# A change to a kernel

A Trainium2 kernel in raw Bass. Each change is traced through the code before it is run; then its result is given, and at the end why.

## The inputs

From the reference program:

~~~python
kernel_name = 'mk_adj_resnorm_d4_adj_r2_aa1e63'
~~~

The reference program's inputs, by name, type and shape:

~~~text
x: float32 [2048, 256]
adj: float32 [2048, 2048]
L0_gnn_W: float32 [8, 256, 32]
L0_gnn_b: float32 [8, 32]
L1_gnn_W: float32 [256, 1024]
L1_gnn_a: float32 [4, 512, 1]
L2_gnn_W1: float32 [512, 256]
L2_gnn_b1: float32 [256]
L2_gnn_W2: float32 [512, 256]
L2_gnn_b2: float32 [256]
L3_gnn_W: float32 [256, 256]
~~~

## The kernel

This version passes the check below. Parts that the changes do not touch are left out, as marked.

~~~python
import math
from contextlib import ExitStack
import concourse.bass as bass
from concourse import mybir
def graph_stack(nc, x_in, adj_in, w0_in, b0_in, w1_in, a_in, w2a_in, b1_in, w2b_in, b2_in, w3_in, out):
    F32, F16, BF16 = mybir.dt.float32, mybir.dt.float16, mybir.dt.bfloat16
    ALU, ACT, AX = mybir.AluOpType, mybir.ActivationFunctionType, mybir.AxisListType
    P = 128
    N, D = x_in.shape
    T = N // P
    H, A2 = a_in.shape[0], a_in.shape[1]
    K2 = D // P
    KI = 2 * K2 * P
    R = 4
    CH = R * P
    PAIRS = (N // CH) * (H // 2)
    STEPS = PAIRS * T
    PW = D + 2
    WS = 64.0
    LCAP = 6 * math.log(2.0)
    SLOPE = 0.01
    EPS = 1e-5
    AHEAD = 3
    NL = 16
    LW = N // (NL // 2)
    JH = T // 2
    ctx = ExitStack()
    with ctx:
        def sb(name, shape, dt):
            return ctx.enter_context(nc.sbuf_tensor(name, shape, dt))
        def sem(name):
            return ctx.enter_context(nc.semaphore(name))
# ... lines 33 to 37 left out
        w2a = sb("w2a", [P, 2, K2, 2 * D], F16)
        w2b = sb("w2b", [P, 2, K2, 2 * D], F16)
# ... lines 40 to 53 left out
        bias0 = total[:, R - 1, :]
# ... lines 55 to 59 left out
        wa = sb("wa", [P, K2, 2, H], F32)
        was = sb("was", [P, 2, K2, 2, H], F16)
# ... lines 62 to 71 left out
        ps = ctx.enter_context(nc.psum_tensor("ps", [P, 8, 512], F32))
        s_dram = nc.dram_tensor("s_scratch", [H, N], F32, kind="Internal").ap()
        def part(base, words, dt, text, **kw):
            v = base[:, words[0]:words[1]]
            if dt is not F32:
                v = v.bitcast(dt)
            return v.rearrange(text, **kw) if text else v
        PSET = T * 2 * PW // 2
# ... lines 80 to 82 left out
        STAGES = 4
        SW = JH * LW
        stage = part(arena, (PSET, PSET + STAGES * SW), F32, "p (s w) -> p s w", s=STAGES)
        w1f = part(arena, (PSET + STAGES * SW, PSET + STAGES * SW + K2 * H * D), F32, "p (k h f) -> p k h f", k=K2, h=H)
        o = PSET + STAGES * SW + K2 * H * D
        abc = part(arena, (o, o + H * A2), F32, "p (h s f) -> p h s f", h=H, s=2)
        VW = T * H * PW // 2
# ... lines 90 to 93 left out
        w3f = part(a_flat, (R * D + K2 * D, R * D + 2 * K2 * D), F32, "p (k f) -> p k f", k=K2)
        r_flat = rho[:, :, :, :].rearrange("p a b c -> p (a b c)")
        w2af = part(r_flat, (0, 4 * D), F32, "p (s k f) -> p k s f", s=2, k=K2)
        w2bf = part(r_flat, (4 * D, 8 * D), F32, "p (s k f) -> p k s f", s=2, k=K2)
        srow = r_flat[0:H, :]
        prod = ring_e[:, :, :].rearrange("p a (h f) -> p (a h) f", f=D)
# ... lines 100 to 103 left out
        ld_w0, ld_w3, ld_w1, ld_w2a, ld_w2b, ld_a, ld_b, ld_b12 = (sem(n) for n in (
            "ld_w0", "ld_w3", "ld_w1", "ld_w2a", "ld_w2b", "ld_a", "ld_b", "ld_b12"))
# ... lines 106 to 108 left out
        s_prod, s_wa, s_wah, s_was = sem("s_prod"), sem("s_wa"), sem("s_wah"), sem("s_was")
        s_xb = sem("s_xb")
        s_hi, s_lo = sem("s_hi"), sem("s_lo")
# ... lines 112 to 128 left out
        s_out = sem("s_out")
        def tiles(eng, lo, hi, body):
            t = lo
            while t % R and t < hi:
                body(t, t % R)
                t += 1
            if hi - t > R:
                with eng.Fori(t // R, hi // R) as r:
                    for u in range(R):
                        body(r * R + u, u)
            else:
                for u in range(t, hi):
                    body(u, u % R)
        def pairs(eng, body, after):
            body(0, 0)
            with eng.Fori(0, PAIRS // 2 - 1) as c:
                body(c * 2 + 1, 1)
                body(c * 2 + 2, 0)
            body(PAIRS - 1, 1)
            after(PAIRS - 1)
        at = bass.ds
        block = ctx.enter_context(nc.Block())
        @block.sync
        def _(sp):
            xr = x_in.rearrange("(t p) d -> p t d", p=P)
            for r in range(R):
                sp.dma_start(x[:, r * R:(r + 1) * R, :], xr[:, r * R:(r + 1) * R, :]).then_inc(ld_x[r], 16)
            adj_n = adj_in.rearrange("c h p w -> (c h) p w")
            for s in range(STAGES):
                sp.dma_start(stage[:, s, :], adj_n[s]).then_inc(ld_adj[s], 16)
            with sp.Fori(1, NL // STAGES) as r:
                for s in range(STAGES):
                    sp.wait_ge(s_cast, r * STAGES + (s - STAGES + 1))
                    sp.dma_start(stage[:, s, :], adj_n[at(r * STAGES + s, 1)].rearrange("a p w -> p (a w)"))\
                      .then_inc(ld_adj[s], 16)
            sp.wait_ge(s_ph, 2 * T)
            sp.dma_start(s_dram, srow).then_inc(s_srow, 16)
            sp.wait_ge(s_srow, 16)
            def load_rho(chunk, b):
                for hh in range(2):
                    sp.dma_start(rho[:, b, hh, :], s_dram[2 * b + hh:2 * b + hh + 1, at(chunk * CH, CH)]
                                 .partition_broadcast(P)).then_inc(ld_rho[b], 16)
            load_rho(0, 0)
            load_rho(0, 1)
            with sp.Fori(1, N // CH) as c:
                for b in range(2):
                    sp.wait_ge(s_a, c * (2 * T) + (b - 1) * T)
                    load_rho(c, b)
            def store(t, u):
                sp.wait_ge(s_norm, t + (3 * T + 1))
                sp.dma_start(out.rearrange("(t p) d -> t p d", p=P)[at(t, 1)].rearrange("a p d -> p (a d)"),
                             x[:, at(t, 1), :].rearrange("p a d -> p (a d)")).then_inc(s_out, 16)
            tiles(sp, 0, T, store)
            sp.wait_ge(s_out, 16 * T)
        prep_w = {0: w0, 2: w2a, 3: w2b, 4: w3}
        def tile_of(buf, t):
            return buf[:, at(t, 1), :].rearrange("p a f -> p (a f)")
        @block.scalar
        def _(act):
            act.dma_start(w0f, w0_in.rearrange("(k p) h e -> p k (h e)", p=P)).then_inc(ld_w0, 16)
            act.dma_start(bias0, b0_in.rearrange("(a n) -> a n", a=1).partition_broadcast(P)).then_inc(ld_b, 16)
            act.dma_start(w1f, w1_in.rearrange("(k p) (h f) -> p k h f", p=P, h=H)).then_inc(ld_w1, 16)
            act.dma_start(abc.rearrange("p h s f -> p (h s f)"),
                          a_in.rearrange("h f a -> (f a) h").rearrange("f h -> h f").rearrange("(b h) f -> b (h f)", b=1)
                          .partition_broadcast(P)).then_inc(ld_a, 16)
            act.dma_start(part(r_flat, (0, 4 * D), F32, "p (c f) -> p c f", c=4),
                          w2a_in.rearrange("(c p) f -> p c f", p=P)).then_inc(ld_w2a, 16)
            act.dma_start(part(r_flat, (4 * D, 8 * D), F32, "p (c f) -> p c f", c=4),
                          w2b_in.rearrange("(c p) f -> p c f", p=P)).then_inc(ld_w2b, 16)
            act.dma_start(w3f, w3_in.rearrange("(k p) f -> p k f", p=P)).then_inc(ld_w3, 16)
            act.wait_ge(ld_w0, 16)
            nc.scalar.activation(w0[:, 0, :, :], w0f, ACT.Copy, scale=WS).then_inc(s_wh, 1)
            def split_hi(k, t, u, src, ready):
                ready(act)
                if not (k == 0 and isinstance(t, int) and t < R):
                    act.wait_ge(s_t, t + (k * T - R + 1))
                nc.scalar.activation(xs[:, u, 0, :], tile_of(src, t), ACT.Copy).then_inc(s_hi, 1)
            def take_t(k, t, u):
                act.wait_ge(s_t, t + (k * T + 1))
                nc.scalar.activation(tile_of(xt, t), tbank[u % 2], ACT.Copy).then_inc(s_xt, 1)
            def take_p(k, t, u):
                act.wait_ge(s_w, t + (k * T + 1))
                b = ps[:, 6 + u % 2, :]
                if k == 1:
                    nc.scalar.activation(srow[:, at(t * P, P)], b[0:H, P:2 * P], ACT.Copy, scale=1 / WS)\
                      .then_inc(s_ph, 1)
                    return
                dst = pset[k % 2][:, at(t, 1), 0, 0:D].rearrange("p a f -> p (a f)")
                src = b[:, D:2 * D] if k in (2, 3) else b[:, 0:D]
                nc.scalar.activation(dst, src, ACT.Copy, scale=disw[:, at(t, 1)] if k == 4 else 1 / WS)\
                  .then_inc(s_ph, 1)
            def joint(k, src, ready):
                for t in range(AHEAD):
                    split_hi(k, t, t, src, lambda e: ready(e, t))
                for t in range(1 + AHEAD - 1, T + AHEAD + 1):
                    if t < T:
                        split_hi(k, t, t % R, src, lambda e: ready(e, t))
                    if t - AHEAD < T:
                        take_t(k, t - AHEAD, (t - AHEAD) % R)
                    if t - AHEAD > 0:
                        take_p(k, t - AHEAD - 1, (t - AHEAD - 1) % R)
            def lagged(k, src, ready):
                for t in range(R):
                    split_hi(k, t, t, src, lambda e: ready(e, t))
                def one(t, u):
                    take_t(k, t - R, u)
                    take_p(k, t - R, u)
                    split_hi(k, t, u, src, lambda e: ready(e, t))
                tiles(act, R, T, one)
                for t in range(T - R, T):
                    take_t(k, t, t % R)
                    take_p(k, t, t % R)
            joint(0, x, lambda e, t: e.wait_ge(ld_x[t // R], 16))
            act.wait_ge(s_w, T)
            for n, bi in enumerate((b1_in, b2_in)):
                act.dma_start(b12[:, n, :], bi.rearrange("(a n) -> a n", a=1).partition_broadcast(P)).then_inc(ld_b12, 16)
            act.wait_ge(s_wa, 2 * K2)
            nc.scalar.activation(was[:, 0], wa[:, :, :, :], ACT.Copy, scale=WS).then_inc(s_wah, 1)
            for buf, src, s in ((w2a, w2af, ld_w2a), (w2b, w2bf, ld_w2b)):
                act.wait_ge(s, 16)
                nc.scalar.activation(buf[:, 0, :, :].rearrange("p k (s f) -> p k s f", s=2), src, ACT.Copy, scale=WS)\
                  .then_inc(s_wh, 1)
            act.wait_ge(ld_w1, 16)
            nc.scalar.activation(w1[:, 0, :, :], w1f.rearrange("p k h f -> p k (h f)"), ACT.Copy, scale=WS).then_inc(s_wh, 1)
            act.wait_ge(ld_w3, 16)
            nc.scalar.activation(w3[:, 0, :, :], w3f, ACT.Copy, scale=WS).then_inc(s_wh, 1)
            act.wait_ge(s_wl, 3)
            lagged(1, x, lambda e, t: e.wait_ge(s_norm, t + 1))
            act.wait_ge(s_bias, 2)
            for h in range(H):
                nc.scalar.activation(bet[:, h, :], dall[:, :, h], ACT.Exp, scale=SLOPE, bias=bias_b[:, h:h + 1])\
                  .then_inc(s_gb, 1)
            for h in range(H):
                nc.scalar.activation(gam[:, h, :], dall[:, :, h], ACT.Exp, scale=1 - SLOPE, bias=bias_g[:, h:h + 1])\
                  .then_inc(s_gb, 1)
            def rho_exp(p, b):
                chunk16 = p // 2 if isinstance(p, int) else None
                act.wait_ge(ld_rho[b], 32 * (chunk16 + 1) if chunk16 is not None else (p + (2 - b)) * 16)
                if isinstance(p, int) and p < 2:
                    pass
                for hh in range(2):
                    h = 2 * b + hh
                    ins = nc.scalar.activation(rho[:, b, hh, :], rho[:, b, hh, :], ACT.Exp, scale=-(1 - SLOPE),
                                               bias=bias_g[:, h:h + 1])
                ins.then_inc(s_rx, 1)
            act.wait_ge(s_bw, 1)
            def value_hi(t, u):
                for half in range(2):
                    act.wait_ge(s_ht, t * 2 + (half + 1))
                    for hh in range(2):
                        h = 2 * half + hh
                        ins = nc.scalar.activation(
                            val[0][:, at(t, 1), h, 0:D].rearrange("p a f -> p (a f)"),
                            ps[:, 2 * u + half, hh * D:(hh + 1) * D], ACT.Copy, scale=betw[:, h, at(t, 1)])
                    ins.then_inc(s_yh, 1)
            tiles(act, 0, T - R, value_hi)
            rho_exp(0, 0)
            def exp_adj(p, q, jt):
                chunk = (p - q) // 2 if isinstance(p, int) else None
                n = p * T + jt
                if not isinstance(n, int) or n >= 2:
                    act.wait_ge(s_a, n - 1)
                col = chunk * CH if chunk is not None else (p - q) * (CH // 2)
                nc.scalar.activation(ring_e[:, jt % 2, :], adj[:, jt, at(col, CH)], ACT.Exp).then_inc(s_e, 1)
            def att_hi(p, jt):
                act.wait_ge(s_a, p * T + (jt + 1))
                if jt > 3:
                    act.wait_ge(s_mm, p * (T - 1) + (jt - 3))
                elif isinstance(p, int) and p == 0:
                    act.wait_ge(s_ht, 2 * R * (jt + 1))
                elif jt == 3:
                    act.wait_ge(s_z, p * (2 * R))
                else:
                    act.wait_ge(s_mm, p * (T - 1) + (jt - 2))
                nc.scalar.activation(ring_hl[:, jt % 4, 0], ring_a[:, jt % 2], ACT.Copy).then_inc(s_ah, 1)
            exp_adj(0, 0, 0)
            exp_adj(0, 0, 1)
            att_hi(0, 0)
            tiles(act, T - R, T, value_hi)
            def pair(p, q):
                for jt in range(T):
                    if isinstance(p, int) and p == 0 and jt < 2:
                        continue
                    exp_adj(p, q, jt)
                    if jt > 0:
                        att_hi(p, jt - 1)
                    elif not isinstance(p, int) or p > 0:
                        att_hi(p - 1, T - 1)
                    if jt == 8 and not (isinstance(p, int) and p == PAIRS - 1):
                        rho_exp(p + 1, 1 - q)
# ... lines 319 to 325 left out
        def _(pe):
            def transpose(k, t, u):
                pe.wait_ge(s_lo, t + (k * T + 1))
                if not (isinstance(t, int) and k == 0 and t < 2):
                    pe.wait_ge(s_xt, t + (k * T - 1))
                for c in range(2 * K2):
                    ins = nc.tensor.transpose(tbank[u % 2][:, c * P:(c + 1) * P],
                                              xs[:, u, c // K2, (c % K2) * P:(c % K2 + 1) * P], ident[:, :])
                ins.then_inc(s_t, 1)
            TERMS = [(0, 0), (0, 1), (1, 0)]
            def project(k, t, u):
                pe.wait_ge(s_xt, t + (k * T + 1))
                if not (isinstance(t, int) and k == 0 and t < 2):
                    pe.wait_ge(s_c, t + (k * T - 1))
                if k == 2 and isinstance(t, int) and t < 2:
                    pe.wait_ge(s_ev, 2 * R * (PAIRS - 1) + 7 + t)
                xtt = tile_of(xt, t)
                bank = ps[:, 6 + u % 2, :]
                def xpart(a, kk):
                    return xtt[:, (a * K2 + kk) * P:(a * K2 + kk + 1) * P]
                steps = [(a, b, kk) for kk in range(K2) for a, b in TERMS]
                if k == 1:
                    for n, (a, b, kk) in enumerate(steps):
                        nc.tensor.matmul(bank[:, 0:H], xpart(a, kk), was[:, b, kk, 1, :],
                                         start=(n == 0), stop=(n == len(steps) - 1))
                    for n, (a, b, kk) in enumerate(steps):
                        ins = nc.tensor.matmul(bank[0:H, P:2 * P], was[:, b, kk, 0, :], xpart(a, kk),
                                               start=(n == 0), stop=(n == len(steps) - 1))
                    ins.then_inc(s_w, 1)
                    return
                w = prep_w[k]
                width = w.shape[3]
                for n, (a, b, kk) in enumerate(steps):
                    ins = nc.tensor.matmul(bank[:, 0:width], xpart(a, kk), w[:, b, kk, :],
                                           start=(n == 0), stop=(n == len(steps) - 1))
                ins.then_inc(s_w, 1)
            def agg_step(a, k, it, bank, j, done):
                width = D + 1 if a == 0 else D
                pp = pset[k % 2]
                lhs = adj[:, j, at(it * P, P)]
                nc.tensor.matmul(ps[:, bank, 0:width], lhs, pp[:, j, 0, 0:width], start=(j == 0), stop=False)
                ins = nc.tensor.matmul(ps[:, bank, 0:D], lhs, pp[:, j, 1, 0:D], start=False, stop=(j == T - 1))
                if done:
                    ins.then_inc(s_acc, 1)
            def group0(a, k, js):
                for j in js:
                    pe.wait_ge(s_c, k * T + j + 1)
                    for it in range(R):
                        if j == 0 and a > 0:
                            pe.wait_ge(s_sum, (a - 1) * T + T - R + it + 1)
                        agg_step(a, k, it, it, j, j == T - 1)
            def joint(k, a, before_agg):
                transpose(k, 0, 0)
                for t in range(T):
                    if t + 1 < T:
                        transpose(k, t + 1, (t + 1) % R)
                    project(k, t, t % R)
                    if t == T // 2:
                        before_agg()
                    if t >= T // 2:
                        j0 = 2 * (t - T // 2)
                        group0(a, k, [j for j in (j0 - 1, j0) if j >= 0])
                group0(a, k, [T - 1])
            def rest(a, knext, ready):
                k = (0, 2, 3, 4)[a]
                def one(t, u):
                    ready(t, u)
                    pe.wait_ge(s_sum, t + (a * T - R + 1))
                    for j in range(T):
                        if j == T // 2 + 2 and knext is not None:
                            transpose(knext, t - R, u)
                        agg_step(a, k, t, u, j, j == T - 1)
                    if knext is not None:
                        project(knext, t - R, u)
                tiles(pe, R, T, one)
            def tail(k, a):
                e = T - R
                plan = [([0, 1, 2, 3], e, None), ([4, 5], e + 1, e), ([6, 7], e + 2, e + 1),
                        ([8, 9], e + 3, e + 2), ([10, 11], None, e + 3), (list(range(e, T)), None, None)]
                for js, tt, tp in plan:
                    group0(a, k, js)
                    if tt is not None:
                        transpose(k, tt, tt % R)
                    if tp is not None:
                        project(k, tp, tp % R)
            pe.wait_ge(s_id, 1)
            pe.wait_ge(s_wl, 1)
            joint(0, 0, lambda: (pe.wait_ge(s_cast, 4), pe.wait_ge(s_one, 1)))
            def cast_ready(t, u):
                pe.wait_ge(s_cast, t + 2 if u % 2 == 0 else t + 1)
            pe.wait_ge(s_was, 1)
            rest(0, 1, cast_ready)
            def values(t, u):
                xtt = tile_of(xt, t)
                for half in range(2):
                    if not (isinstance(t, int) and t < R):
                        pe.wait_ge(s_yl, t * 2 + (half + 1 - 2 * R))
                    steps = [(a, b, kk) for kk in range(K2) for a, b in TERMS]
                    for n, (a, b, kk) in enumerate(steps):
                        ins = nc.tensor.matmul(ps[:, 2 * u + half, :],
                                               xtt[:, (a * K2 + kk) * P:(a * K2 + kk + 1) * P],
                                               w1[:, b, kk, half * 512:(half + 1) * 512],
                                               start=(n == 0), stop=(n == len(steps) - 1))
                    ins.then_inc(s_ht, 1)
            for t in range(T - R, T):
                transpose(1, t, t % R)
                project(1, t, t % R)
                if t == T - 3:
                    pe.wait_ge(s_wl, 5)
                    pe.wait_ge(s_sum, T - 2)
                    values(0, 0)
                if t == T - 2:
                    pe.wait_ge(s_sum, T)
                    values(1, 1)
            pe.wait_ge(s_xt, 2 * T)
            values(2, 2)
            pe.wait_ge(s_c, 2 * T)
            values(3, 3)
            tiles(pe, R, T, values)
            pe.wait_ge(s_bl, 1)
            def pair(p, q):
                first = isinstance(p, int) and p == 0
                for jt in range(T):
                    pe.wait_ge(s_al[jt % 2], p * (T // 2) + (jt // 2 + 1))
                    for b in range(2 * R):
                        hh, it = b // R, b % R
                        if jt == 0 and first:
                            pe.wait_ge(s_yl, 2 * T - 2 * R + b + 1)
                        if jt == 0 and not first:
                            pe.wait_ge(s_ev, p * (2 * R) + (b + 1 - 2 * R))
                        h = 2 * q + hh
                        hi = ring_hl[:, jt % 4, 0, hh, it * P:(it + 1) * P]
# ... lines 458 to 466 left out
            pairs(pe, pair, lambda p: None)
            pe.wait_ge(s_ev, 2 * R * (PAIRS - 1) + 6)
            joint(2, 1, lambda: None)
            rest(1, 3, lambda t, u: None)
# ... lines 471 to 475 left out
        def _(dve):
# ... lines 477 to 479 left out
            def cast(n, s, r):
                dve.wait_ge(ld_adj[s], r * 16)
                src = stage[:, s, :].rearrange("p (j w) -> p j w", j=JH)
                nc.vector.tensor_copy(adj[:, (s % 2) * JH:(s % 2 + 1) * JH, at(n, LW)], src).then_inc(s_cast, 1)
            def cast_n(n):
                cast((n // 2) * LW, n % STAGES, n // STAGES + 1)
            def split_lo(k, t, u, src):
                dve.wait_ge(s_hi, t + (k * T + 1))
                nc.vector.tensor_sub(xs[:, u, 1, :], tile_of(src, t), xs[:, u, 0, :]).then_inc(s_lo, 1)
            def take(k, t, u):
                dve.wait_ge(s_ph, t + (k * T + 1))
                b = ps[:, 6 + u % 2, :]
                if k == 1:
                    nc.vector.tensor_scalar(tile_of(dall, t), b[:, 0:H], 1 / WS, None, ALU.mult).then_inc(s_c, 1)
                    return
                hi = pset[k % 2][:, at(t, 1), 0, 0:D].rearrange("p a f -> p (a f)")
                lo = pset[k % 2][:, at(t, 1), 1, 0:D].rearrange("p a f -> p (a f)")
                ot = tile_of(own, t)
                if k in (2, 3):
                    nc.vector.scalar_tensor_tensor(ot, b[:, 0:D], 1 / WS, b12[:, k - 2, :],
                                                   op0=ALU.mult, op1=ALU.add)
                if k == 4:
                    nc.vector.tensor_scalar(ot, b[:, 0:D], disw[:, at(t, 1)], None, ALU.mult)
                src = b[:, D:2 * D] if k in (2, 3) else b[:, 0:D]
                nc.vector.scalar_tensor_tensor(lo, src, disw[:, at(t, 1)] if k == 4 else 1 / WS, hi,
                                               op0=ALU.mult, op1=ALU.subtract).then_inc(s_c, 1)
            def hold(s, value):
                dve.wait_ge(s, value)
                nc.vector.memset(held[:, :], 0.0)
            def statistics(l, slot):
                nc.vector.bn_stats(stat[:, slot, :], total[:, slot, :]).then_inc(s_stat, 1)
                hold(s_stat, l + 1)
                nc.vector.bn_aggr(mv[:, slot, :], stat[:, slot, :]).then_inc(s_aggr, 1)
            def normalise(l, slot, xt_):
                dve.wait_ge(s_rstd, l + 1)
                nc.vector.tensor_scalar(xt_, total[:, slot, :], mv[:, slot, 0:1], rstd[:, slot:slot + 1],
                                        ALU.subtract, ALU.mult).then_inc(s_norm, 1)
            def stages(a, k, t, u):
                q, l = t + a * T, t + (a - 2) * T
                acc, xt_, ot, ht_, tot = ps[:, u, 0:D], tile_of(x, t), tile_of(own, t), tile_of(hid, t), total[:, u, :]
                def first():
                    if a == 0 and isinstance(t, int) and t == 0:
                        dve.wait_ge(s_xb, T)
                    dve.wait_ge(s_acc, q + 1)
                    if a == 0:
                        nc.vector.tensor_copy(deg[:, at(t, 1)], ps[:, u, D:D + 1]).then_inc(s_deg, 1)
                        nc.vector.tensor_tensor(tot, acc, xt_, ALU.add).then_inc(s_sum, 1)
                    else:
                        nc.vector.tensor_tensor(ht_ if a == 1 else ot, acc, ot, ALU.add).then_inc(s_sum, 1)
                def relu():
                    dve.wait_ge(s_sum, q + 1)
                    if a == 1:
                        nc.vector.tensor_scalar(ht_, ht_, 0.0, None, ALU.max).then_inc(s_h, 1)
                    elif a == 2:
                        nc.vector.scalar_tensor_tensor(ot, ot, 0.0, ht_, op0=ALU.max, op1=ALU.add).then_inc(s_u, 1)
                    else:
                        nc.vector.tensor_scalar(ot, ot, dis[:, at(t, 1)], 0.0, ALU.mult, ALU.max).then_inc(s_u, 1)
                def residual():
                    dve.wait_ge(s_u, l + 1)
                    if a == 2:
                        nc.vector.scalar_tensor_tensor(tot, ot, 0.0, xt_, op0=ALU.max, op1=ALU.add).then_inc(s_v, 1)
                    else:
                        nc.vector.tensor_tensor(tot, ot, xt_, ALU.add).then_inc(s_v, 1)
                def stats():
                    if a == 0:
                        dve.wait_ge(s_sum, q + 1)
                    else:
                        dve.wait_ge(s_v, l + 1)
                    nc.vector.bn_stats(stat[:, u, :], tot).then_inc(s_stat, 1)
                def aggregate_stats():
                    hold(s_stat, q + 1)
                    nc.vector.bn_aggr(mv[:, u, :], stat[:, u, :]).then_inc(s_aggr, 1)
                out_ = [first]
                if a > 0:
                    out_.append(relu)
                if a > 1:
                    out_.append(residual)
                if a != 1:
                    out_ += [stats, aggregate_stats]
                late_ = [lambda: normalise(q, u, xt_)] if a != 1 else []
                if k is not None:
                    late_.append(lambda: split_lo(k, t, u, hid if a == 1 else x))
                return out_, late_
            def aggregate(a, k, extra=lambda t: None):
                lines = [sum(stages(a, k, t, t), []) for t in range(R)]
                for line in lines:
                    line[0]()
                for s in range(1, len(lines[0]) + R - 1):
                    for t in range(R):
                        if 1 <= s - t < len(lines[t]):
                            lines[t][s - t]()
                def one(t, u):
                    if isinstance(t, int):
                        extra(t)
                    early, late_ = stages(a, k, t, u)
                    for st in early:
                        st()
                    if k is not None:
                        take(k, t - R, u)
                    for st in late_:
                        st()
                if a == 0:
                    for t in range(R, 2 * R):
                        one(t, t % R)
                    tiles(dve, 2 * R, T, one)
                else:
                    tiles(dve, R, T, one)
                if k is not None:
                    for t in range(T - R, T):
                        take(k, t, t % R)
            CASTS_AT = {5: 0, 6: 1, 8: 2, 9: 3, 11: 4, 13: 5, 15: 6}
            for t in range(T + AHEAD + 1):
                if t < T:
                    dve.wait_ge(ld_x[t // R], 16)
                    split_lo(0, t, t % R, x)
                if t > AHEAD:
                    take(0, t - AHEAD - 1, (t - AHEAD - 1) % R)
                if t - AHEAD in CASTS_AT:
                    cast_n(CASTS_AT[t - AHEAD])
                if t - AHEAD in (8, 10, 12, 14):
                    n = (t - AHEAD - 8) // 2
                    dve.wait_ge(s_prod, n + 1)
                    nc.vector.reduce_sum(wa[:, n // 2, n % 2, :], prod, axis=AX.X).then_inc(s_wa, 1)
            def weight_lo(n, buf, src):
                dve.wait_ge(s_wh, n + 1)
                for kk in range(K2):
                    hi, lo = buf[:, 0, kk, :], buf[:, 1, kk, :]
                    if n in (1, 2):
                        hi, lo = (v.rearrange("p (s f) -> p s f", s=2) for v in (hi, lo))
                    ins = nc.vector.scalar_tensor_tensor(lo, src[:, kk], WS, hi, op0=ALU.mult, op1=ALU.subtract)
                ins.then_inc(s_wl, 1)
            cast_n(7)
            dve.wait_ge(s_wah, 1)
            nc.vector.scalar_tensor_tensor(was[:, 1], wa[:, :, :, :], WS, was[:, 0], op0=ALU.mult, op1=ALU.subtract)\
              .then_inc(s_was, 1)
            weight_lo(1, w2a, w2af)
            cast_n(8)
            weight_lo(2, w2b, w2bf)
            cast_n(9)
            cast_n(10)
            def late(t):
                if t == R:
                    cast_n(11)
                if t == R + 1:
                    cast_n(12)
                    cast_n(13)
                if t == R + 2:
                    cast_n(14)
                    cast_n(15)
                if t == R + 3:
                    weight_lo(3, w1, w1f.rearrange("p k h f -> p k (h f)"))
                    weight_lo(4, w3, w3f)
            aggregate(0, 1, late)
            dve.wait_ge(s_c, 2 * T)
            nc.vector.reduce_max(dmx[:, :], dall[:, :, :].rearrange("p t h -> p h t"), axis=AX.X).then_inc(s_dmx, 1)
            dve.wait_ge(s_dmb, 1)
            nc.vector.tensor_scalar(bias_b[:, :], dmb[:, :], -SLOPE, None, ALU.mult).then_inc(s_bias, 1)
            nc.vector.tensor_scalar(bias_g[:, :], dmb[:, :], -(1 - SLOPE), LCAP, ALU.mult, ALU.add).then_inc(s_bias, 1)
            dve.wait_ge(s_gb, H)
            nc.vector.tensor_scalar(betw[:, :, :], bet[:, :, :], 1 / WS, None, ALU.mult).then_inc(s_bw, 1)
            nc.vector.tensor_scalar(bet4[:, :, :], bet[:, :, :], float(H), None, ALU.mult).then_inc(s_bw, 1)
            dve.wait_ge(s_bw, 2)
            def value_lo(t, u):
                for half in range(2):
                    dve.wait_ge(s_yh, t * 2 + (half + 1))
                    for hh in range(2):
                        h = 2 * half + hh
                        ins = nc.vector.scalar_tensor_tensor(
                            val[1][:, at(t, 1), h, 0:D].rearrange("p a f -> p (a f)"),
                            ps[:, 2 * u + half, hh * D:(hh + 1) * D], betw[:, h, at(t, 1)],
                            val[0][:, at(t, 1), h, 0:D].rearrange("p a f -> p (a f)"),
                            op0=ALU.mult, op1=ALU.subtract)
                    ins.then_inc(s_yl, 1)
# ... lines 653 to 657 left out
            for t in range(1, R):
                value_lo(t, t)
            tiles(dve, R, T - R, value_lo)
            dve.wait_ge(s_gb, 2 * H)
            def cap_rho(p, b):
                dve.wait_ge(s_rx, p + 1)
                nc.vector.tensor_scalar(rho[:, b], rho[:, b], math.exp(LCAP), None, ALU.min).then_inc(s_rho, 1)
            cap_rho(0, 0)
            def weights(p, q, jt):
# ... lines 667 to 679 left out
            def att_lo(m, jt):
                dve.wait_ge(s_ah, m + 1)
                nc.vector.tensor_sub(ring_hl[:, jt % 4, 1], ring_a[:, jt % 2], ring_hl[:, jt % 4, 0])\
                  .then_inc(s_al[0], 1)
# ... lines 684 to 687 left out
            def take_attention(p, q):
                first = (p - q) * 2
                for b in range(2 * R + 1):
# ... lines 691 to 702 left out
                    nc.vector.scalar_tensor_tensor(dst, ps[:, b, 0:D], rden[:, b:b + 1], xt_,
                                                   op0=ALU.mult, op1=ALU.add).then_inc(s_ev, 1)
            def chunk_statistics(p):
                first = (p - 1) * 2
                dve.wait_ge(s_ev, p * (2 * R) + 2 * R)
                for it in range(R):
                    statistics(first + (T + it), it)
            def chunk_normalise(p):
                first = (p - 1) * 2
                for it in range(R):
                    normalise(first + (T + it), it, tile_of(x, first + it))
            def pair(p, q):
                first = isinstance(p, int) and p == 0
                for jt in range(T):
# ... lines 717 to 720 left out
                    if not first:
                        if jt == 2:
                            take_attention(p - 1, 1 - q)
                        if q == 0 and jt == 5:
                            chunk_statistics(p - 1)
                        if q == 0 and jt == 8:
                            chunk_normalise(p - 1)
                    if jt == 12 and not (isinstance(p, int) and p == PAIRS - 1):
                        cap_rho(p + 1, 1 - q)
            def end(p):
                for t in range(AHEAD):
                    split_lo(2, t, t, x)
                take_attention(p, 1)
            pairs(dve, pair, end)
            dve.wait_ge(ld_b12, 32)
            for t in range(AHEAD, T + AHEAD + 1):
                if t < T:
                    split_lo(2, t, t % R, x)
                if t == AHEAD:
                    chunk_statistics(PAIRS - 1)
                if t == AHEAD + 1:
                    chunk_normalise(PAIRS - 1)
                if t > AHEAD:
                    take(2, t - AHEAD - 1, (t - AHEAD - 1) % R)
            aggregate(1, 3)
            aggregate(2, 4)
            aggregate(3, None)
        @block.gpsimd
        def _(pool):
            nc.gpsimd.memset(ident[:, :], 0.0).then_inc(s_id0, 1)
            nc.gpsimd.memset(pset[0][:, :, 0, D:D + 1], 1.0).then_inc(s_one, 1)
            pool.wait_ge(s_id0, 1)
            nc.gpsimd.affine_select(out=ident[:, :], in_=ident[:, :], compare_op=ALU.not_equal, fill=1.0, base=0,
                                    pattern=[[-1, P]], channel_multiplier=1).then_inc(s_id, 1)
            nc.gpsimd.memset(neghalf[:, :], -0.5).then_inc(s_nh, 1)
            nc.gpsimd.memset(epsv[:, :], EPS).then_inc(s_nh, 1)
            pool.wait_ge(s_nh, 2)
            pool.wait_ge(ld_w1, 16)
            pool.wait_ge(ld_a, 16)
            for n in range(2 * K2):
                if n:
                    pool.wait_ge(s_wa, n)
                nc.gpsimd.tensor_tensor(prod, w1f[:, n // 2], abc[:, :, n % 2, :], ALU.mult).then_inc(s_prod, 1)
            pool.wait_ge(ld_b, 16)
            def add_b0(t, u):
                pool.wait_ge(s_lo, t + 1)
                nc.gpsimd.tensor_tensor(tile_of(x, t), tile_of(x, t), bias0, ALU.add).then_inc(s_xb, 1)
            tiles(pool, 0, T, add_b0)
            def inv_std(l, slot):
                pool.wait_ge(s_aggr, l + 1)
                nc.gpsimd.tensor_tensor(veps[:, slot:slot + 1], mv[:, slot, 1:2], epsv[:, :], ALU.add).then_inc(s_ve, 1)
                pool.wait_ge(s_ve, l + 1)
                nc.gpsimd.tensor_tensor(rstd[:, slot:slot + 1], veps[:, slot:slot + 1], neghalf[:, 0:1], ALU.pow)\
                  .then_inc(s_rstd, 1)
            tiles(pool, 0, T, inv_std)
            pool.wait_ge(s_dmx, 1)
            nc.gpsimd.partition_all_reduce(dmb[:, :], dmx[:, :], P, bass.bass_isa.ReduceOp.max).then_inc(s_dmb, 1)
            pool.wait_ge(s_deg, T)
            nc.gpsimd.tensor_scalar(degp[:, :], deg[:, :], 1.0, None, ALU.add).then_inc(s_degp, 1)
            pool.wait_ge(s_degp, 1)
            nc.gpsimd.tensor_tensor(dis[:, :], degp[:, :], neghalf[:, :], ALU.pow).then_inc(s_dis, 1)
            pool.wait_ge(s_dis, 1)
            nc.gpsimd.tensor_scalar(disw[:, :], dis[:, :], 1 / WS, None, ALU.mult).then_inc(s_disw, 1)
            def att_lo(m, jt):
                pool.wait_ge(s_ah, m + 1)
                nc.gpsimd.tensor_sub(ring_hl[:, jt % 4, 1], ring_a[:, jt % 2], ring_hl[:, jt % 4, 0])\
                  .then_inc(s_al[1], 1)
            def pair(p, q):
                first = isinstance(p, int) and p == 0
                for jt in range(1, T, 2):
                    att_lo(p * T + jt, jt)
                    if jt == 5 and q == 0 and not first:
                        for it in range(R):
                            inv_std((p - 2) * 2 + (T + it), it)
            pairs(pool, pair, lambda p: [inv_std((p - 1) * 2 + (T + it), it) for it in range(R)])
            tiles(pool, 2 * T, 4 * T, inv_std)
_ORDER = ["x", "adj", "L0_gnn_W", "L0_gnn_b", "L1_gnn_W", "L1_gnn_a", "L2_gnn_W1", "L2_gnn_b1", "L2_gnn_W2",
          "L2_gnn_b2", "L3_gnn_W"]
def kernel(**inputs):
# ... lines 800 to 813 left out
    for k in _ORDER:
        a = np.ascontiguousarray(host[k])
        arrays[f"in_{k}"] = a
        args.append(nc.dram_tensor(f"in_{k}", a.shape, _mybir.dt.from_np(a.dtype), kind="ExternalInput").ap())
    args.append(nc.dram_tensor("out_x", host["x"].shape, _mybir.dt.float32, kind="ExternalOutput").ap())
# ... lines 819 to 822 left out
~~~

## The check

Each version is built for the chip and then run in the instruction-level simulator with its race detector on. The run must end, and the outputs must be finite and agree with the reference within bounds. A version can fail by a data race, a semaphore race, a deadlock, NaN or inf, wrong values, a read of memory that it has not written, or a refusal by the build. The simulator fills memory that was never written with NaN and refuses most reads of bytes that still belong to an earlier tile. The race detector takes semaphore waits and drains, with what follows from them, as order. Queue order serves between TensorE's matmuls and transposes, except in the row-tile case below; on another engine it does not order a compute instruction's write after an earlier compute instruction's read, whatever the distance. It also counts as data races, when nothing orders them, two engines on one PSUM bank and 32-partition quadrant, reads included; two matmuls from different row tiles of one tiling mode into one bank and quadrant; and two Pool instructions in which different Q7 cores both read or both write the same 16 partitions, the cores being counted from each operand's start partition. A wait on an engine's compute instruction covers its earlier compute instructions. Most reads of SBUF or PSUM bytes last written under another tensor's name are refused, padding included.

## Change 1, to the kernel above

~~~diff
--- before.py
+++ after.py
@@ -153,9 +153,18 @@
             xr = x_in.rearrange("(t p) d -> p t d", p=P)
             for r in range(R):
                 sp.dma_start(x[:, r * R:(r + 1) * R, :], xr[:, r * R:(r + 1) * R, :]).then_inc(ld_x[r], 16)
+            sp.dma_start(bias0, b0_in.rearrange("(a n) -> a n", a=1).partition_broadcast(P)).then_inc(ld_b, 16)
             adj_n = adj_in.rearrange("c h p w -> (c h) p w")
             for s in range(STAGES):
                 sp.dma_start(stage[:, s, :], adj_n[s]).then_inc(ld_adj[s], 16)
+            sp.dma_start(w1f, w1_in.rearrange("(k p) (h f) -> p k h f", p=P, h=H)).then_inc(ld_w1, 16)
+            sp.dma_start(abc.rearrange("p h s f -> p (h s f)"),
+                         a_in.rearrange("h f a -> a (h f)").partition_broadcast(P)).then_inc(ld_a, 16)
+            sp.dma_start(part(r_flat, (0, 4 * D), F32, "p (c f) -> p c f", c=4),
+                         w2a_in.rearrange("(c p) f -> p c f", p=P)).then_inc(ld_w2a, 16)
+            sp.dma_start(part(r_flat, (4 * D, 8 * D), F32, "p (c f) -> p c f", c=4),
+                         w2b_in.rearrange("(c p) f -> p c f", p=P)).then_inc(ld_w2b, 16)
+            sp.dma_start(w3f, w3_in.rearrange("(k p) f -> p k f", p=P)).then_inc(ld_w3, 16)
             with sp.Fori(1, NL // STAGES) as r:
                 for s in range(STAGES):
                     sp.wait_ge(s_cast, r * STAGES + (s - STAGES + 1))
@@ -186,16 +195,6 @@
         @block.scalar
         def _(act):
             act.dma_start(w0f, w0_in.rearrange("(k p) h e -> p k (h e)", p=P)).then_inc(ld_w0, 16)
-            act.dma_start(bias0, b0_in.rearrange("(a n) -> a n", a=1).partition_broadcast(P)).then_inc(ld_b, 16)
-            act.dma_start(w1f, w1_in.rearrange("(k p) (h f) -> p k h f", p=P, h=H)).then_inc(ld_w1, 16)
-            act.dma_start(abc.rearrange("p h s f -> p (h s f)"),
-                          a_in.rearrange("h f a -> (f a) h").rearrange("f h -> h f").rearrange("(b h) f -> b (h f)", b=1)
-                          .partition_broadcast(P)).then_inc(ld_a, 16)
-            act.dma_start(part(r_flat, (0, 4 * D), F32, "p (c f) -> p c f", c=4),
-                          w2a_in.rearrange("(c p) f -> p c f", p=P)).then_inc(ld_w2a, 16)
-            act.dma_start(part(r_flat, (4 * D, 8 * D), F32, "p (c f) -> p c f", c=4),
-                          w2b_in.rearrange("(c p) f -> p c f", p=P)).then_inc(ld_w2b, 16)
-            act.dma_start(w3f, w3_in.rearrange("(k p) f -> p k f", p=P)).then_inc(ld_w3, 16)
             act.wait_ge(ld_w0, 16)
             nc.scalar.activation(w0[:, 0, :, :], w0f, ACT.Copy, scale=WS).then_inc(s_wh, 1)
             def split_hi(k, t, u, src, ready):
@@ -231,10 +230,13 @@
                 for t in range(R):
                     split_hi(k, t, t, src, lambda e: ready(e, t))
                 def one(t, u):
+                    if not (isinstance(t, int) and t == R):
+                        take_p(k, t - R - 1, (u - 1) % R)
                     take_t(k, t - R, u)
-                    take_p(k, t - R, u)
                     split_hi(k, t, u, src, lambda e: ready(e, t))
-                tiles(act, R, T, one)
+                one(R, 0)
+                tiles(act, R + 1, T, one)
+                take_p(k, T - R - 1, R - 1)
                 for t in range(T - R, T):
                     take_t(k, t, t % R)
                     take_p(k, t, t % R)
@@ -242,12 +244,12 @@
             act.wait_ge(s_w, T)
             for n, bi in enumerate((b1_in, b2_in)):
                 act.dma_start(b12[:, n, :], bi.rearrange("(a n) -> a n", a=1).partition_broadcast(P)).then_inc(ld_b12, 16)
-            act.wait_ge(s_wa, 2 * K2)
-            nc.scalar.activation(was[:, 0], wa[:, :, :, :], ACT.Copy, scale=WS).then_inc(s_wah, 1)
             for buf, src, s in ((w2a, w2af, ld_w2a), (w2b, w2bf, ld_w2b)):
                 act.wait_ge(s, 16)
                 nc.scalar.activation(buf[:, 0, :, :].rearrange("p k (s f) -> p k s f", s=2), src, ACT.Copy, scale=WS)\
                   .then_inc(s_wh, 1)
+            act.wait_ge(s_wa, 2 * K2)
+            nc.scalar.activation(was[:, 0], wa[:, :, :, :], ACT.Copy, scale=WS).then_inc(s_wah, 1)
             act.wait_ge(ld_w1, 16)
             nc.scalar.activation(w1[:, 0, :, :], w1f.rearrange("p k h f -> p k (h f)"), ACT.Copy, scale=WS).then_inc(s_wh, 1)
             act.wait_ge(ld_w3, 16)
@@ -380,11 +382,11 @@
                     if t + 1 < T:
                         transpose(k, t + 1, (t + 1) % R)
                     project(k, t, t % R)
-                    if t == T // 2:
+                    if t == T - R:
                         before_agg()
-                    if t >= T // 2:
-                        j0 = 2 * (t - T // 2)
-                        group0(a, k, [j for j in (j0 - 1, j0) if j >= 0])
+                    if t >= T - R:
+                        j0 = (T // R) * (t - T + R)
+                        group0(a, k, range(j0 - 1 if j0 else 0, j0 + R - 1))
                 group0(a, k, [T - 1])
             def rest(a, knext, ready):
                 k = (0, 2, 3, 4)[a]
@@ -392,16 +394,17 @@
                     ready(t, u)
                     pe.wait_ge(s_sum, t + (a * T - R + 1))
                     for j in range(T):
-                        if j == T // 2 + 2 and knext is not None:
-                            transpose(knext, t - R, u)
+                        if j == 4 and knext is not None and not (isinstance(t, int) and t == R):
+                            project(knext, t - R - 1, (u - 1) % R)
                         agg_step(a, k, t, u, j, j == T - 1)
                     if knext is not None:
-                        project(knext, t - R, u)
-                tiles(pe, R, T, one)
+                        transpose(knext, t - R, u)
+                one(R, 0)
+                tiles(pe, R + 1, T, one)
             def tail(k, a):
                 e = T - R
-                plan = [([0, 1, 2, 3], e, None), ([4, 5], e + 1, e), ([6, 7], e + 2, e + 1),
-                        ([8, 9], e + 3, e + 2), ([10, 11], None, e + 3), (list(range(e, T)), None, None)]
+                plan = [([0, 1, 2], e, e - 1), ([3, 4], e + 1, e), ([5, 6], e + 2, e + 1),
+                        ([7, 8], e + 3, e + 2), ([9, 10], None, e + 3), (list(range(11, T)), None, None)]
                 for js, tt, tp in plan:
                     group0(a, k, js)
                     if tt is not None:
@@ -427,6 +430,7 @@
                                                w1[:, b, kk, half * 512:(half + 1) * 512],
                                                start=(n == 0), stop=(n == len(steps) - 1))
                     ins.then_inc(s_ht, 1)
+            project(1, T - R - 1, R - 1)
             for t in range(T - R, T):
                 transpose(1, t, t % R)
                 project(1, t, t % R)
@@ -562,32 +566,30 @@
                 return out_, late_
             def aggregate(a, k, extra=lambda t: None):
                 lines = [sum(stages(a, k, t, t), []) for t in range(R)]
-                for line in lines:
-                    line[0]()
-                for s in range(1, len(lines[0]) + R - 1):
-                    for t in range(R):
-                        if 1 <= s - t < len(lines[t]):
-                            lines[t][s - t]()
+                for s, st in enumerate(lines[0]):
+                    st()
+                    if 0 < s < R:
+                        lines[s][0]()
+                rows = len(lines[0])
+                for s in range(1, rows + 1):
+                    for t in (1, 2):
+                        if 1 <= s - (t - 1) < rows:
+                            lines[t][s - (t - 1)]()
+                for st in lines[3][1:]:
+                    st()
                 def one(t, u):
                     if isinstance(t, int):
                         extra(t)
-                    early, late_ = stages(a, k, t, u)
-                    for st in early:
+                    if k is not None and not (isinstance(t, int) and t == R):
+                        take(k, t - R - 1, (u - 1) % R)
+                    for st in sum(stages(a, k, t, u), []):
                         st()
-                    if k is not None:
-                        take(k, t - R, u)
-                    for st in late_:
-                        st()
-                if a == 0:
-                    for t in range(R, 2 * R):
-                        one(t, t % R)
-                    tiles(dve, 2 * R, T, one)
-                else:
-                    tiles(dve, R, T, one)
+                one(R, 0)
+                tiles(dve, R + 1, T, one)
                 if k is not None:
-                    for t in range(T - R, T):
+                    for t in range(T - R - 1, T):
                         take(k, t, t % R)
-            CASTS_AT = {5: 0, 6: 1, 8: 2, 9: 3, 11: 4, 13: 5, 15: 6}
+            CASTS_AT = {5: 0, 7: 1, 9: 2, 11: 3}
             for t in range(T + AHEAD + 1):
                 if t < T:
                     dve.wait_ge(ld_x[t // R], 16)
@@ -596,10 +598,6 @@
                     take(0, t - AHEAD - 1, (t - AHEAD - 1) % R)
                 if t - AHEAD in CASTS_AT:
                     cast_n(CASTS_AT[t - AHEAD])
-                if t - AHEAD in (8, 10, 12, 14):
-                    n = (t - AHEAD - 8) // 2
-                    dve.wait_ge(s_prod, n + 1)
-                    nc.vector.reduce_sum(wa[:, n // 2, n % 2, :], prod, axis=AX.X).then_inc(s_wa, 1)
             def weight_lo(n, buf, src):
                 dve.wait_ge(s_wh, n + 1)
                 for kk in range(K2):
@@ -608,24 +606,25 @@
                         hi, lo = (v.rearrange("p (s f) -> p s f", s=2) for v in (hi, lo))
                     ins = nc.vector.scalar_tensor_tensor(lo, src[:, kk], WS, hi, op0=ALU.mult, op1=ALU.subtract)
                 ins.then_inc(s_wl, 1)
+            def sum_products(n):
+                dve.wait_ge(s_prod, n + 1)
+                nc.vector.reduce_sum(wa[:, n // 2, n % 2, :], prod, axis=AX.X).then_inc(s_wa, 1)
+            sum_products(0)
+            cast_n(4)
+            sum_products(1)
+            weight_lo(1, w2a, w2af)
+            cast_n(5)
+            sum_products(2)
+            cast_n(6)
+            weight_lo(2, w2b, w2bf)
+            sum_products(3)
             cast_n(7)
             dve.wait_ge(s_wah, 1)
             nc.vector.scalar_tensor_tensor(was[:, 1], wa[:, :, :, :], WS, was[:, 0], op0=ALU.mult, op1=ALU.subtract)\
               .then_inc(s_was, 1)
-            weight_lo(1, w2a, w2af)
-            cast_n(8)
-            weight_lo(2, w2b, w2bf)
-            cast_n(9)
-            cast_n(10)
             def late(t):
-                if t == R:
-                    cast_n(11)
-                if t == R + 1:
-                    cast_n(12)
-                    cast_n(13)
-                if t == R + 2:
-                    cast_n(14)
-                    cast_n(15)
+                for n in {R: (8, 9), R + 1: (10,), R + 2: (11, 12), R + 3: (13, 14, 15)}[t]:
+                    cast_n(n)
                 if t == R + 3:
                     weight_lo(3, w1, w1f.rearrange("p k h f -> p k (h f)"))
                     weight_lo(4, w3, w3f)
@@ -755,17 +754,17 @@
             nc.gpsimd.memset(neghalf[:, :], -0.5).then_inc(s_nh, 1)
             nc.gpsimd.memset(epsv[:, :], EPS).then_inc(s_nh, 1)
             pool.wait_ge(s_nh, 2)
+            pool.wait_ge(ld_b, 16)
+            def add_b0(t, u):
+                pool.wait_ge(s_lo, t + 1)
+                nc.gpsimd.tensor_tensor(tile_of(x, t), tile_of(x, t), bias0, ALU.add).then_inc(s_xb, 1)
+            tiles(pool, 0, T, add_b0)
             pool.wait_ge(ld_w1, 16)
             pool.wait_ge(ld_a, 16)
             for n in range(2 * K2):
                 if n:
                     pool.wait_ge(s_wa, n)
                 nc.gpsimd.tensor_tensor(prod, w1f[:, n // 2], abc[:, :, n % 2, :], ALU.mult).then_inc(s_prod, 1)
-            pool.wait_ge(ld_b, 16)
-            def add_b0(t, u):
-                pool.wait_ge(s_lo, t + 1)
-                nc.gpsimd.tensor_tensor(tile_of(x, t), tile_of(x, t), bias0, ALU.add).then_inc(s_xb, 1)
-            tiles(pool, 0, T, add_b0)
             def inv_std(l, slot):
                 pool.wait_ge(s_aggr, l + 1)
                 nc.gpsimd.tensor_tensor(veps[:, slot:slot + 1], mv[:, slot, 1:2], epsv[:, :], ALU.add).then_inc(s_ve, 1)
~~~

### Trace

1. The diff, hunk by hunk.
 - SP: takes over the loads of bias0, w1f, abc, w2af, w2bf and w3f (ld_b, ld_w1, ld_a, ld_w2a, ld_w2b, ld_w3). The a_in pattern is rewritten.
 - ACT prologue: loses those loads and keeps w0f.
 - ACT `lagged`: take_p lags one more tile, with a peeled `one(R, 0)` and a trailing `take_p(k, T - R - 1, R - 1)`.
 - ACT: the w2a/w2b casts now precede was[:, 0].
 - PE `joint`: group0 starts at t = T - R. PE `rest`: project lags one tile at j == 4, transpose goes last. `tail`: new plan. A project(1, 11, 3) is added.
 - DVE `aggregate`: new interleave of `lines`, take lagged by one. CASTS_AT, sum_products, weight_lo and `late` are reordered.
 - Pool: add_b0 moves before the products.

2. Sizes. CASTS_AT, `tail` and the s_cast counts fit T = 16, R = 4, K2 = 2, H = 4, NL = 16 and D = 256.

3. SP loads. Does a consumer lose its wait? bias0 is read by Pool after `pool.wait_ge(ld_b, 16)`, and w1f and abc after ld_w1 and ld_a. ACT waits on ld_w2a, ld_w2b, ld_w1 and ld_w3 before its casts, and DVE's weight_lo follows through s_wh. The old chain on a_in and the new "h f a -> a (h f)" both give one row of H*A2 elements in order (a has size 1, since one row fills H*A2 words). Each load writes the buffer it wrote before, and each semaphore keeps a single issuer. This closes.

4. Pool order. add_b0 waits `s_lo, t + 1`, which the DVE loop supplies before sum_products(0). bias0 is total slot 3. Its first overwrite is first() of tile 3, after the s_xb >= 16 wait in first() of tile 0, which is still called first. The products then alternate through s_prod and s_wa: n = 1 waits s_wa 1, n = 3 waits s_wa 3. This closes.

5. DVE prologue. PE's before_agg at t = 12 needs s_cast 4. project(0, 12) waits s_c 11, and DVE casts 3 right after take(0, 10), so no cycle appears. weight_lo(1) waits s_wh 2; ACT casts w2a after s_w 16 without needing s_wa, so the swap on ACT matches. sum_products(3) gives s_wa 4, then s_wah, then the DVE wait on s_wah. The casts stay in order 0 to 15, so the SP wait r*4+s-3 still frees each stage.

6. `late` needs integer t from 4 to 7. `one(R, 0)` gives 4; tiles(5, 16) gives 5, 6, 7 by its while loop, then Fori over 2..4. The dictionary covers exactly 4..7. PE's cast_ready at t = 8 needs 10 (casts 8 and 9 at DVE t = 4), and at t = 12 needs 14 (cast 13 at DVE t = 7). This closes.

7. The pipeline in rest(0, 1), middle trip t = 8. PE projects tile 3 at j = 4, needing s_xt 20 (ACT trip 7) and s_c 18, that is take of tile 1 (DVE trip 6). It then transposes tile 4, needing s_lo 21 and s_xt 19. ACT trip 8 runs take_p(3), take_t(4), split_hi(8). DVE trip 8 runs take(3), then the stages of tile 8. split_lo(8) waits for split_hi(8), which waits for transpose 4, which depends only on tiles already finished. Last trips: ACT ends with take_p(11), PE with project(1, 11, 3), and DVE takes 11..15. Counts agree.

8. PSUM reuse. Bank 6+u%2 is protected by the s_c wait for tile t-2, tbank by s_xt for tile t-2, and bank u by s_sum. project inside an accumulation goes to bank 6 or 7. By the Trainium skill's PSUM page, first_mm clears bits only in its own bank, so the sum in bank u survives.

9. `joint`: the j ranges are 0..2, 3..6, 7..10, 11..14, then 15; each once. `tail`: 0..2, 3..4, 5..6, 7..8, 9..10, 11..15; each once, with project 11..15 and transpose 12..15. At its second-last row s_c for j = 10 comes from take(10) in DVE trip 15. Both close.

10. aggregate(0, 1). The stage list is first, stats, aggregate_stats, normalise, split_lo: five entries. The enumerate loop reaches s = 1, 2, 3 and so calls first() of tiles 1, 2 and 3. Tiles 1 and 2 then run entries 1..4 staggered, and tile 3 runs lines[3][1:]. total slot 0 is rewritten at t = 4 after split_lo(0), whose s_hi wait follows s_norm, so the normalise read is ordered.

11. Does the same loop work for every a? For a = 2, k = 4 the list has seven entries, and for a = 3, k = None it has six; both reach s = 3. For a = 1, k = 3: `out_ = [first]`, relu appended, `if a != 1` skips the statistics, late_ is only split_lo. That is three entries.

12. Run a = 1. `for s, st in enumerate(lines[0])` gives s = 0: first(0); s = 1: relu(0), first(1); s = 2: split_lo(0), first(2). The loop ends there, and `lines[3][0]()` would need s = 3. The second loop, with rows = 3, handles only tiles 1 and 2. Then `for st in lines[3][1:]` starts with relu(3). first() of tile 3 is never issued.

13. Values: aggregate(0) leaves s_sum at 16, and first(0), first(1), first(2) bring it to 19. relu(3) has q = 3 + 16 = 19 and executes `dve.wait_ge(s_sum, q + 1)`, that is 20. Only first() on DVE increments s_sum in the printed lines, and the next first() lies behind this wait. The old code called every line[0]() up front.

14. Other engines: PE at rest(1, 3), t = 7 waits s_sum 7+16-3 = 20 too and stops. ACT stops at split_hi of tile 3. No other engine can raise s_sum.

15. Parts of kernel, pair, take_attention and weights are left out; their printed neighbours are unchanged, and relu's exact count implies that nothing hidden adds to s_sum. The earlier phases showed no unordered access. The forecast is a hang at relu of tile 3 in aggregate(1, 3), met on every schedule.

Verdict before the run: it deadlocks (chance of passing: 2 in 100).

### Result

The version deadlocked.

~~~text
DeadlockException: Deadlock detected!
simulate(): machine quiescent with 19 timeline(s) still parked — deadlock:
  core 0 I-10370: parked on SemWait { wait: SyncWait { sync_type: semaphore, id: 136, ant_name: Some("s_sum"), wait_mode: sem_ge_imm, wait_value: Some(20), wait_reg: None }, receive_overhead_ns: 7 }
  core 0 I-11608: parked on SemWait { wait: SyncWait { sync_type: semaphore, id: 145, ant_name: Some("s_aggr"), wait_mode: sem_ge_reg, wait_value: None, wait_reg: Some("Pool_tmp_11605") }, receive_overhead_ns: 35 }
[cut]
~~~

## Trying a fix

Steps 12 and 13 found it: `s_sum` stays at 19 against the printed wait for 20, shared by DVE's `relu` and PE's tile 7. Pool's `s_aggr` wait is downstream; the rest is cut. The repair must issue tile 3's `first()` even when `lines[0]` is short.

~~~diff
--- before.py
+++ after.py
@@ -567,6 +567,7 @@
             def aggregate(a, k, extra=lambda t: None):
                 lines = [sum(stages(a, k, t, t), []) for t in range(R)]
-                for s, st in enumerate(lines[0]):
-                    st()
+                for s in range(max(len(lines[0]), R)):
+                    if s < len(lines[0]):
+                        lines[0][s]()
                     if 0 < s < R:
                         lines[s][0]()
~~~

With three entries the loop now runs s = 0 to 3, so `first()` of tile 3 lifts `s_sum` to 20 before its `relu`. Lists of five, six and seven entries keep their order. PE tile 7 then proceeds and `tail` keeps its counts. The risk is a fault hidden in the phases after the hang, especially the left-out ACT and PE calls around k = 3 and 4; the printed waits for those phases look complete. Chance of passing: 88 in 100.

The patched version passed the check.

The run confirms that issuing `first()` for tile 3 ends the hang, and that the printed phases behind it pass; the patched version was not run on a chip. It cures the fault and gives up nothing of the change. The cause's "shared by DVE's `relu` and PE's tile 7" is false of the hang: PE likely stops in trip 5, at `project` of tile 0, its `s_xt` at 48 against 49. That rests on a left-out ACT readiness line.

## Why change 1 failed

The rule comes from the code: a semaphore wait needs its increment, and one queued behind the wait cannot supply it. Before the change `for line in lines: line[0]()` issued every tile's first stage up front, whatever the list's length. A chip would hang too (not run); the Trainium skill's page on debugging hangs lists unsatisfiable semaphore waits as a cause.

The trace in hindsight. The forecast was right. Steps 11 to 13 decided it.

Step 14 is false where it says "PE at rest(1, 3), t = 7 waits s_sum 7+16-3 = 20 too and stops". With ACT stopped at split_hi of tile 3, as the same step says, take_t of tile 0 never runs and s_xt stays at 48. PE then stops in trip 5, at the `project` of tile 0 at j = 4, which waits s_xt 0 + 48 + 1 = 49. The ACT stop itself rests on a left-out readiness line.

Step 15's claim about hidden increments was inference; the patched version's pass agrees with it. That pass also agrees with what steps 3 to 10 conclude, under this check and not for the chip.

To carry over. When a loop over one tile's stage list also starts the other tiles, run it for the shortest list any call builds, and check that every tile's first stage is still issued before a wait that counts it.
